# A change to a kernel

A Trainium2 kernel in Tile. Each change is traced through the code before it is run; then its result is given, and at the end why.

## The inputs

From the reference program:

~~~python
kernel_name = 'mk_gnn_resnorm_d2_gnn_r8_4ca959'
~~~

The reference program's inputs, by name, type and shape:

~~~text
x: float32 [1250, 512]
src: int32 [40000]
dst: int32 [40000]
edge_attr_64: float32 [40000, 64]
L0_gnn_ln1_g: float32 [512]
L0_gnn_ln1_b: float32 [512]
L0_gnn_Wl: float32 [512, 512]
L0_gnn_Wr: float32 [512, 512]
L0_gnn_att: float32 [8, 64]
L0_gnn_gat_bias: float32 [512]
L0_gnn_ln2_g: float32 [512]
L0_gnn_ln2_b: float32 [512]
L0_gnn_W1: float32 [512, 2048]
L0_gnn_b1: float32 [2048]
L0_gnn_W2: float32 [2048, 512]
L0_gnn_b2: float32 [512]
L1_gnn_W_e: float32 [64, 512]
L1_gnn_b_e: float32 [512]
L1_gnn_W1: float32 [512, 1024]
L1_gnn_b1: float32 [1024]
L1_gnn_g1: float32 [1024]
L1_gnn_beta1: float32 [1024]
L1_gnn_W2: float32 [1024, 512]
L1_gnn_b2: float32 [512]
L1_gnn_g2: float32 [512]
L1_gnn_beta2: float32 [512]
L1_gnn_eps: float32 []
~~~

## The kernel

This version passes the check below. Parts that the changes do not touch are left out, as marked.

~~~python
from contextlib import ExitStack
import concourse.bass as bass
import concourse.tile as tile
from concourse import mybir
from concourse._compat import with_exitstack
F32 = mybir.dt.float32
BF16 = mybir.dt.bfloat16
I32 = mybir.dt.int32
AF = mybir.ActivationFunctionType
OP = mybir.AluOpType
AX = mybir.AxisListType
PSUM = bass.MemoryType.PSUM
DRAM = bass.MemoryType.DRAM
P = 128
N = 1250
D = 512
HEADS = 8
CH = D // HEADS
E = 40000
ED = 64
FF = 4 * D
KD = D // P
NB = 10
PN = [128] * 9 + [98]
# ... lines 25 to 32 left out
BIG = 1e30
# ... lines 34 to 36 left out
def general_path(ctx, tc, x, src, dst, edge_attr, ln1_g, ln1_b, Wl, Wr, att, gat_bias,
# ... lines 38 to 41 left out
    def after(ins, others, why):
        for o in others:
            tc.add_manual_dep(ins.ins, o.ins.name, sync_dep, reason=why)
    def scatter(table, idx, rows, bound, group, fill):
        s = nc.gpsimd.indirect_dma_start(
            out=table, out_offset=bass.IndirectOffsetOnAxis(ap=idx, axis=0),
            in_=rows, in_offset=None, bounds_check=bound, oob_is_err=False)
        tc.declare_no_dep(s.ins, group=group, reason="rows are unique")
        tc.add_to_no_dep_group(group, s.ins)
        after(s, [fill], "the table is filled first")
        return s
    def gather(rows, table, idx):
        return nc.gpsimd.indirect_dma_start(
            out=rows, out_offset=None, in_=table,
            in_offset=bass.IndirectOffsetOnAxis(ap=idx, axis=0))
    dram = ctx.enter_context(tc.tile_pool(name="dram", bufs=1, space=DRAM))
    xl_t = dram.tile([N, D], F32, name="xl_t")
# ... lines 59 to 62 left out
    xb_t = dram.tile([N, D], F32, name="xb_t")
    agg_t = dram.tile([N, D], F32, name="agg_t")
    aggc_t = dram.tile([NT, D], F32, name="aggc_t")
    const = ctx.enter_context(tc.tile_pool(name="const", bufs=1))
    x_sb = const.tile([P, NB, D], F32, name="x_sb")
    nc.sync.dma_start(x_sb[:, 0:9, :], x[0:1152, :].rearrange("(b p) d -> p b d", p=P))
    nc.sync.dma_start(x_sb[:PN[9], 9, :], x[1152:N, :])
    def row(ap, n, name, pool=const):
        t = pool.tile([P, n], F32, name=name)
        nc.sync.dma_start(t, bass.AP(tensor=ap.tensor, offset=ap.offset, ap=[[0, P], [1, n]]))
        return t
    jp = const.tile([P, P], I32, name="jp")
    nc.gpsimd.iota(jp, pattern=[[1, P]], base=0, channel_multiplier=-1)
    ident = const.tile([P, P], F32, name="ident")
    nc.vector.tensor_scalar(ident, jp, 0.0, None, op0=OP.is_equal)
# ... lines 78 to 87 left out
    ln_eps = const.tile([P, 1], F32, name="ln_eps")
    nc.vector.memset(ln_eps, LN_EPS)
    src_i = const.tile([P, NT], I32, name="src_i")
# ... lines 91 to 93 left out
    first = const.tile([P, 3], F32, name="first")
    att_b = row(att, D, "att_b")
    gatb_b = row(gat_bias, D, "gatb_b")
    ln2g_b = row(ln2_g, D, "ln2g_b")
    ln2b_b = row(ln2_b, D, "ln2b_b")
    b2_b = row(b2, D, "b2_b")
    be_b = row(b_e, D, "be_b")
    eps1 = row(eps, 1, "eps1")
    nc.vector.tensor_scalar(eps1, eps1, 1.0, None, op0=OP.add)
    cols = const.tile([P, 52], F32, name="cols")
    with tc.tile_pool(name="colsp", bufs=1) as cp, tc.tile_pool(name="colsq", bufs=1, space=PSUM) as cq:
        rows = cp.tile([52, P], F32, name="rows")
        at = 0
# ... lines 107 to 109 left out
        pt = cq.tile([P, 52], F32, name="pt")
# ... lines 111 to 114 left out
    def row_stats(pool, mv, b, t):
        st = pool.tile([P, 6], F32, name="st", bufs=3)
        nc.vector.bn_stats(st[:PN[b]], t)
        nc.vector.bn_aggr(mv[:PN[b], b, :], st[:PN[b]])
    def inverse_std(rs, var):
        nc.scalar.activation(rs, var, AF.Sqrt, bias=ln_eps)
        nc.vector.reciprocal(rs, rs)
    with tc.tile_pool(name="fillp", bufs=1) as fp:
# ... lines 123 to 138 left out
        wl = wp.tile([P, KD, D], F32, name="wl")
        nc.sync.dma_start(wl, Wl.rearrange("(k p) d -> p k d", p=P))
        wr = wp.tile([P, KD, D], F32, name="wr")
# ... lines 142 to 144 left out
        sp = s1.enter_context(tc.tile_pool(name="sp", bufs=1))
# ... lines 146 to 195 left out
                    same = sw.tile([EP, EP], BF16, name="same")
# ... lines 197 to 216 left out
        mv = np_.tile([P, NB, 2], F32, name="mv", bufs=1)
# ... lines 218 to 220 left out
        rs = np_.tile([P, NB], F32, name="rs", bufs=1)
# ... lines 222 to 229 left out
            pt = nq.tile([P, KD, P], F32, name="pt1")
            for k in range(KD):
                nc.tensor.transpose(pt[:, k, :pn], h[:pn, k * P:(k + 1) * P], ident[:pn, :pn])
            hT = np_.tile([P, KD, P], F32, name="hT")
            nc.scalar.copy(hT[:, :, :pn], pt[:, :, :pn])
            for w, table in ((wl, xl_t), (wr, xr_t)):
                pm = nq.tile([P, D], F32, name="pm")
                for k in range(KD):
                    nc.tensor.matmul(pm[:pn], hT[:, k, :pn], w[:, k, :], start=(k == 0), stop=(k == KD - 1))
                o = np_.tile([P, D], F32, name="xo", bufs=3)
# ... lines 240 to 244 left out
    w1 = ffw.tile([P, KD, FF], F32, name="w1")
    nc.sync.dma_start(w1, W1.rearrange("(k p) f -> p k f", p=P))
    G = 8
# ... lines 248 to 251 left out
        ep = s2.enter_context(tc.tile_pool(name="ep", bufs=2))
# ... lines 253 to 279 left out
            S = pool.tile([P, 4, P], F32, name="S")
# ... lines 281 to 290 left out
                xr = ep.tile([P, 4, D], F32, name="xr", bufs=3)
# ... lines 292 to 354 left out
    ffx = s23.enter_context(tc.tile_pool(name="ffx", bufs=1))
    w2 = ffx.tile([P, FF // P, D], F32, name="w2")
    nc.sync.dma_start(w2, W2.rearrange("(k p) d -> p k d", p=P))
    x1 = ffx.tile([P, NB, D], F32, name="x1")
    mv = ffx.tile([P, NB, 2], F32, name="mv3")
    nc.vector.memset(mv, 0.0)
    with ExitStack() as s3:
        mp = s3.enter_context(tc.tile_pool(name="mp", bufs=1))
        mw = s3.enter_context(tc.tile_pool(name="mw", bufs=3))
# ... lines 364 to 427 left out
            none = mw.tile([P, 1], F32, name="none")
# ... lines 429 to 437 left out
            den = mw.tile([P, 2, HEADS], F32, name="den")
            nc.vector.tensor_mul(den[:pn, 0, :], w[:pn, 0, :], tb[:pn, D:D + HEADS])
            nc.vector.tensor_mul(den[:pn, 1, :], w[:pn, 1, :], sm[:pn, 0:HEADS])
            rd = mw.tile([P, HEADS], F32, name="rd")
# ... lines 442 to 455 left out
    with ExitStack() as s3:
        mp = s3.enter_context(tc.tile_pool(name="mp2", bufs=1))
        mw = s3.enter_context(tc.tile_pool(name="mw2", bufs=3))
        hp = s3.enter_context(tc.tile_pool(name="hp", bufs=2))
        hq = s3.enter_context(tc.tile_pool(name="hq", bufs=2, space=PSUM))
        rs = mp.tile([P, NB], F32, name="rs3")
        inverse_std(rs, mv[:, :, 1])
        mv2 = mp.tile([P, NB, 2], F32, name="mv4")
        nc.vector.memset(mv2, 0.0)
        for n0, nn in NCH:
# ... lines 466 to 478 left out
            uT = hp.tile([P, FF // P, 512], F32, name="uT", bufs=1)
            for f in range(FF // P):
                pu = hq.tile([P, 512], F32, name="pu", bufs=3)
# ... lines 482 to 488 left out
                py = hq.tile([P, D], F32, name="py")
# ... lines 490 to 499 left out
        for b in range(NB):
# ... lines 501 to 503 left out
            xb = mw.tile([P, D], F32, name="xb")
# ... lines 505 to 507 left out
    vp = ctx.enter_context(tc.tile_pool(name="vp", bufs=1))
# ... lines 509 to 513 left out
    with ExitStack() as s4:
        fp = s4.enter_context(tc.tile_pool(name="fp", bufs=3))
        fq = s4.enter_context(tc.tile_pool(name="fq", bufs=2, space=PSUM))
# ... lines 517 to 519 left out
        for t0 in range(0, NT, 4):
# ... lines 521 to 533 left out
            S = same_dst(fp, fq, t0, n)
            for j in range(n):
                k0 = (j % 2) * ED
# ... lines 537 to 541 left out
            for j in range(n):
                ps = fq.tile([P, D], F32, name="ps5")
# ... lines 544 to 552 left out
    with ExitStack() as s5:
        lp = s5.enter_context(tc.tile_pool(name="lp", bufs=1))
        lw = s5.enter_context(tc.tile_pool(name="lw", bufs=3))
        lq = s5.enter_context(tc.tile_pool(name="lq", bufs=2, space=PSUM))
# ... lines 557 to 560 left out
        hT = lp.tile([P, KD, N], F32, name="hT5")
        agg_read = None
        for b in range(NB):
            pn = PN[b]
            ns = slice(b * P, b * P + pn)
            h = lw.tile([P, D], F32, name="h5")
# ... lines 567 to 578 left out
        def layer(src_t, nk, w, nf, bias, gain, beta, name):
            z = lp.tile([P, nf, N], F32, name=name)
            mv = lp.tile([P, nf, 2], F32, name=name + "mv")
            for f in range(nf):
                st = lw.tile([P, 3, 6], F32, name="st5")
# ... lines 584 to 602 left out
        mv = lp.tile([P, NB, 2], F32, name="mv6")
        nc.vector.memset(mv, 0.0)
        for b in range(NB):
            pn = PN[b]
            pt = lq.tile([P, D], F32, name="pt7", tag="pt6")
            for k in range(KD):
                nc.tensor.transpose(pt[:pn, k * P:(k + 1) * P], z2[:, k, b * P:b * P + pn], ident)
            xv = x_sb[:pn, b, :]
            nc.vector.tensor_add(xv, xv, pt[:pn])
            row_stats(lw, mv, b, xv)
        rs = lp.tile([P, NB], F32, name="rs6")
        inverse_std(rs, mv[:, :, 1])
        for b in range(NB):
            pn = PN[b]
            o = lw.tile([P, D], F32, name="o6")
            nc.vector.tensor_scalar(o[:pn], x_sb[:pn, b, :], mv[:pn, b, 0:1], rs[:pn, b:b + 1],
                                    op0=OP.subtract, op1=OP.mult)
            nc.sync.dma_start(out[b * P:b * P + pn, :], o[:pn])
KB = [56, 40, 37, 35, 33, 32, 31, 29, 27, 25]
# ... lines 622 to 629 stand in the diff
    cut = [k * i // n for i in range(n + 1)]
    return [(a, b - a) for a, b in zip(cut, cut[1:])]
@with_exitstack
def gnn_kernel(ctx, tc, x, src, dst, edge_attr, ln1_g, ln1_b, Wl, Wr, att, gat_bias,
               ln2_g, ln2_b, W1, b1, W2, b2, W_e, b_e, V1, c1, g1, beta1, V2, c2, g2, beta2,
# ... lines 635 to 640 stand in the diff
    def scatter(table, idx, rows, bound, group):
        s = nc.gpsimd.indirect_dma_start(
            out=table, out_offset=bass.IndirectOffsetOnAxis(ap=idx, axis=0),
            in_=rows, in_offset=None, bounds_check=bound, oob_is_err=False)
        tc.declare_no_dep(s.ins, group=group, reason="rows are unique")
        tc.add_to_no_dep_group(group, s.ins)
        return s
    def gather(rows, table, idx):
        return nc.gpsimd.indirect_dma_start(
            out=rows, out_offset=None, in_=table,
            in_offset=bass.IndirectOffsetOnAxis(ap=idx, axis=0))
# ... lines 652 to 657 stand in the diff
        t = pool.tile([P, n], F32, name=name)
        nc.sync.dma_start(t, bass.AP(tensor=ap.tensor, offset=ap.offset, ap=[[0, P], [1, n]]))
        return t
    jp = const.tile([P, P], I32, name="jp")
    nc.gpsimd.iota(jp, pattern=[[1, P]], base=0, channel_multiplier=-1)
    ident = const.tile([P, P], F32, name="ident")
    nc.vector.tensor_scalar(ident, jp, 0.0, None, op0=OP.is_equal)
    ones = const.tile([P, P], F32, name="ones")
    nc.vector.memset(ones, 1.0)
    ln_eps = const.tile([P, 1], F32, name="ln_eps")
    nc.vector.memset(ln_eps, LN_EPS)
    def inverse_std(rs, var):
        nc.scalar.activation(rs, var, AF.Sqrt, bias=ln_eps[:rs.shape[0]])
        nc.vector.reciprocal(rs, rs)
    def row_stats(pool, mv, t):
        st = pool.tile([P, 6], F32, name="st", bufs=3)
        n = t.shape[0]
        nc.vector.bn_stats(st[:n], t)
        nc.vector.bn_aggr(mv, st[:n])
    v_i = const.tile([P, NB], I32, name="v_i")
    v_c = const.tile([P, NB], I32, name="v_c")
    w_i = const.tile([P, NB], I32, name="w_i")
# ... lines 680 to 685 stand in the diff
        d_i = kp.tile([EP, ET], I32, name="d_i")
        nc.sync.dma_start(d_i, dst.rearrange("(p t) -> p t", p=EP))
        d2_i = kp.tile([EP, ET], I32, name="d2_i")
        nc.vector.memset(d2_i, float(1 << 20))
        nc.sync.dma_start(d2_i[0:EP - 1, :], dst[1:1 + (EP - 1) * ET].rearrange("(p t) -> p t", t=ET))
        nc.sync.dma_start(d2_i[EP - 1:EP, 0:ET - 1], dst[None, 1 + (EP - 1) * ET:E])
# ... lines 692 to 706 stand in the diff
            hi_i = hp.tile([EP, ET], I32, name="hi_i")
            nc.vector.tensor_scalar(hi_i, d_i, LOB, None, op0=OP.arith_shift_right)
# ... lines 709 to 719 left out
            pc = kq.tile([HI, LO], F32, name="pc", tag="s")
            for t in range(ET):
                nc.tensor.matmul(pc, oh_hi[:, :, t], oh_lo[:, :, t], start=(t == 0), stop=(t == ET - 1))
# ... lines 723 to 728 stand in the diff
            nc.vector.tensor_copy(cv[:, 1, :], pc)
            base = kp.tile([HI, LO], F32, name="base")
            nc.vector.tensor_tensor_scan(base, cv[:, 1, :], cv[:, 1, :], 0.0, op0=OP.add, op1=OP.max)
            po = kq.tile([HI, 1], F32, name="po", tag="s")
            nc.tensor.matmul(po, upper[:HI, :HI], base[:, LO - 1:LO], start=True, stop=True)
            off = kp.tile([HI, 1], F32, name="off")
            nc.vector.tensor_copy(off, po)
            nc.vector.scalar_tensor_tensor(cv[:, 0, :], base, off, cv[:, 1, :], op0=OP.add, op1=OP.subtract)
# ... lines 737 to 743 stand in the diff
        nc.vector.memset(mv, 0.0)
        for b in range(NB):
# ... lines 746 to 785 stand in the diff
            for j in range(2):
                nc.tensor.matmul(pl[32 * q:32 * q + 32, j, :], cv[:, j, :], hsel[:, q, :], start=True, stop=True)
        rec = kp.tile([P, NB, 4], F32, name="rec")
        nc.vector.memset(rec, 0.0)
        nc.vector.tensor_copy(rec[:, :, 0:2], pl.rearrange("p j b -> p b j"))
        nid = kp.tile([P, NB], F32, name="nid")
# ... lines 792 to 794 left out
        key = kp.tile([P, NB], F32, name="key")
        nc.vector.tensor_scalar(key, rec[:, :, 1], 127.0, 2048.0, op0=OP.min, op1=OP.mult)
        nc.vector.tensor_sub(key, key, nid)
        kd = kp.tile([P, NB, P], F32, name="kd")
        nc.vector.tensor_mul(kd, ident[:, None, :].to_broadcast([P, NB, P]),
                             key[:, :, None].to_broadcast([P, NB, P]))
        pk = kq.tile([P, NB, P], F32, name="pk")
        for b0 in range(0, NB, 4):
            b1_ = min(b0 + 4, NB)
            nc.tensor.matmul(pk[:, b0:b1_, :], ones, kd[:, b0:b1_, :], start=True, stop=True)
        rank = kp.tile([P, NB], F32, name="rank")
        junk = kp.tile([P, NB * P], F32, name="junk")
        for b in range(NB):
            nc.vector.tensor_scalar(junk, pk.rearrange("p b n -> p (b n)"), key[:, b:b + 1], None,
                                    op0=OP.is_gt, op1=OP.add, accum_out=rank[:, b:b + 1])
# ... lines 810 to 815 stand in the diff
        kb = kp.tile([P, NB], F32, name="kb")
        for b in range(NB):
            nc.vector.memset(kb[:, b:b + 1], float(KB[b]))
        first = kp.tile([P, NB], F32, name="first")
        nc.vector.tensor_scalar(first, kb, -1.0, float(E), op0=OP.mult, op1=OP.add)
        nc.vector.tensor_tensor(first, first, so[:, :, 0], op=OP.min)
        nc.vector.tensor_copy(w_i, first)
        nc.vector.tensor_copy(v_i, so[:, :, 2])
        nc.vector.tensor_scalar(v_c, so[:, :, 2], float(N - 1), None, op0=OP.min)
        skip = kp.tile([P, NB], F32, name="skip")
        nc.vector.tensor_sub(skip, so[:, :, 0], first)
        s_n = kp.tile([P, KS], I32, name="s_n")
        src_v = src.rearrange("(e o) -> e o", o=1)
        for b in range(NB):
            gather(s_n[:, KO[b]:KO[b] + KB[b]], src_v, w_i[:, b:b + 1])
# ... lines 831 to 843 left out
        nc.vector.tensor_scalar(src_i, s_f, float(N), None, op0=OP.add)
# ... lines 845 to 854 left out
        nc.vector.tensor_reduce(bad1, pb, axis=AX.X, op=OP.max)
        nc.vector.tensor_scalar(flag, bad1, 1.0, None, op0=OP.min)
        project()
    def short_path():
        with ExitStack() as sa:
            fast = sa.enter_context(tc.tile_pool(name="fast", bufs=1))
            fdram = sa.enter_context(tc.tile_pool(name="fdram", bufs=1, space=DRAM))
            xb_t = fdram.tile([N + 1, D], F32, name="xb_t")
            x_out = fast.tile([P, NB, D], F32, name="x_out")
            be_b = row(b_e, D, "be_b", fast)
            eps1 = row(eps, 1, "eps1", fast)
            nc.vector.tensor_scalar(eps1, eps1, 1.0, None, op0=OP.add)
            with ExitStack() as s1:
                attention(s1, xb_t, x_out, be_b)
            with ExitStack() as s2:
                second(s2, xb_t, x_out, eps1)
# ... lines 871 to 1058 stand in the diff
        nc.sync.dma_start(v1, V1.rearrange("(k p) f -> p k f", p=P))
        v2 = vp.tile([P, 2 * KD, D], F32, name="v2")
        nc.sync.dma_start(v2, V2.rearrange("(k p) d -> p k d", p=P))
# ... lines 1062 to 1065 left out
        hT = vp.tile([P, KD, N], F32, name="hT5")
        z1 = vp.tile([P, 2 * KD, N], F32, name="z1")
        st1 = vp.tile([P, 2 * KD, 3, 6], F32, name="st1")
        lw = s2.enter_context(tc.tile_pool(name="lw2", bufs=2))
        lq = s2.enter_context(tc.tile_pool(name="lq2", bufs=1, space=PSUM))
        def dense(pz, src_t, nk, w, f, i):
            n0, nn = NCH[i]
# ... lines 1073 to 1075 left out
        def first_dense(i):
            n0, nn = NCH[i]
# ... lines 1078 to 1083 left out
        with ExitStack() as s3:
            xp_ = s3.enter_context(tc.tile_pool(name="xsp", bufs=5))
            ep = s3.enter_context(tc.tile_pool(name="ep", bufs=2))
            eq = s3.enter_context(tc.tile_pool(name="eq", bufs=2, space=PSUM))
            hq = s3.enter_context(tc.tile_pool(name="hq", bufs=1, space=PSUM))
# ... lines 1089 to 1110 left out
            def edges(b, at0, cn, eaT, pd):
                for d0 in range(0, cn, 4):
                    dn = min(4, cn - d0)
                    xs = xp_.tile([P, 4, D], F32, name="xs")
                    for j in range(dn):
                        at = at0 + d0 + j
                        gather(xs[:, j, :], xb_t, src_i[:, at:at + 1])
                    for j in range(0, dn, 2):
# ... lines 1119 to 1124 left out
                        xv = xs[:, j:j + m, :]
                        nc.vector.tensor_add(xv, xv, pe[:, :m, :])
# ... lines 1127 to 1133 stand in the diff
                pt = hq.tile([P, KD, P], F32, name="pt6", tag="pt5")
                for k in range(KD):
                    nc.tensor.transpose(pt[:, k, :], h[:, k * P:(k + 1) * P], ident)
                nc.scalar.copy(hT[:, :, b * P:b * P + pn], pt[:, :, :pn])
            units = [(b, e0, en, c0, min(8, en - c0)) for b in range(NB) for e0, en in parts(KB[b], 28)
                     for c0 in range(0, en, 8)]
            work, at = None, 0
            eaT = turn(*units[0])
            for n, (b, e0, en, c0, cn) in enumerate(units):
                if e0 == 0 and c0 == 0:
                    pd = hq.tile([P, 2, D], F32, name="pd")
                    nc.vector.memset(pd, 0.0)
                ahead = turn(*units[n + 1]) if n + 1 < len(units) else None
                for _ in edges(b, KO[b] + e0 + c0, cn, eaT, pd):
                    if work is not None and next(work, 0) == 0:
                        work = None
                eaT = ahead
                if e0 + c0 + cn == KB[b]:
                    finish(b, pd)
                    if b in (3, 7, 9):
                        for _ in work or ():
                            pass
                        work = first_dense(at)
# ... lines 1157 to 1159 left out
        lp = s2.enter_context(tc.tile_pool(name="lp", bufs=1))
# ... lines 1161 to 1177 left out
        st2 = lp.tile([P, KD, 3, 6], F32, name="st2")
# ... lines 1179 to 1190 left out
        def add_back(f):
            for n0, nn in NCH:
                pt = tq.tile([P, 4, P], F32, name="pt7", tag="pz2")
                blocks = range(n0 // P, (n0 + nn + P - 1) // P)
# ... lines 1195 to 1198 left out
                xv = x_out[:, full[0]:full[0] + nb, f * P:(f + 1) * P]
                nc.vector.tensor_add(xv, xv, pt[:, :nb, :])
                for b in blocks:
                    pn = PN[b]
                    if pn < P:
                        xv = x_out[:pn, b, f * P:(f + 1) * P]
# ... lines 1205 to 1211 left out
        mv = lp.tile([P, NB, 2], F32, name="mv6")
# ... lines 1213 to 1215 left out
        rs = lp.tile([P, NB], F32, name="rs6")
# ... lines 1217 to 1226 left out
    args = (x, src, dst, edge_attr, ln1_g, ln1_b, Wl, Wr, att, gat_bias, ln2_g, ln2_b, W1, b1, W2, b2,
# ... lines 1228 to 1237 left out
def kernel(**inputs):
# ... lines 1239 to 1244 left out
    arrays, args = {}, []
    for name in _INS:
# ... lines 1247 to 1250 left out
        args.append(nc.dram_tensor(f"in_{name}_dram", a.shape, _mybir.dt.from_np(a.dtype), kind="ExternalInput").ap())
# ... lines 1252 to 1256 left out
~~~

## The check

Each version is built for the chip and then run in the instruction-level simulator with its race detector on. The run must end, and the outputs must be finite and agree with the reference within bounds. A version can fail by a data race, a semaphore race, a deadlock, NaN or inf, wrong values, a read of memory that it has not written, or a refusal by the build. The simulator fills memory that was never written with NaN and refuses most reads of bytes that still belong to an earlier tile. Tile gives a tile its slot at its first write; tiles of one tag take their slots in the order in which the code first writes them, while other ready work may be reordered; a deadlock over slots is found when the kernel is built.

## Change 1, to the kernel above

~~~diff
--- before.py
+++ after.py
@@ -622,8 +622,11 @@
 KO = [sum(KB[:b]) for b in range(NB)]
 KS = sum(KB)
 NP = NB * P
-XW = D + HEADS
-CN, GB = 4, 7
+CX = CH + 1
+XW = HEADS * CX
+CN, GB = 5, 6
+GN = 20
+ORDER = range(NB - 1, -1, -1)
 NEG = 1e38
 def parts(k, most):
     n = -(-k // most)
@@ -635,6 +638,7 @@
                eps, out):
     nc = tc.nc
     sync_dep = mybir.DependencyInfo(mybir.DependencyClass.Sync, mybir.DependencyReason.DATA)
+    no_sync = mybir.DependencyInfo(mybir.DependencyClass.NoSync, mybir.DependencyReason.DATA)
     def after(ins, others, why):
         for o in others:
             tc.add_manual_dep(ins.ins, o.ins.name, sync_dep, reason=why)
@@ -652,6 +656,7 @@
     dram = ctx.enter_context(tc.tile_pool(name="dram", bufs=1, space=DRAM))
     xl_t = dram.tile([N + 1, XW], F32, name="xl_t")
     hn_t = dram.tile([N, D], F32, name="hn_t")
+    xx_t = dram.tile([N, 2 * D], F32, name="xx_t")
     tab_t = dram.tile([NP, 4], F32, name="tab_t")
     const = ctx.enter_context(tc.tile_pool(name="const", bufs=1))
     def row(ap, n, name, pool=const):
@@ -680,6 +685,7 @@
     src_i = const.tile([P, KS], I32, name="src_i")
     flag = const.tile([1, 1], I32, name="flag")
     cols = const.tile([P, 68], F32, name="cols")
+    ncols = const.tile([P, 2 * KD], F32, name="ncols")
     with ExitStack() as s0:
         kp = s0.enter_context(tc.tile_pool(name="kp", bufs=1))
         kq = s0.enter_context(tc.tile_pool(name="kq", bufs=1, space=PSUM))
@@ -692,15 +698,17 @@
         x_sb = kp.tile([P, NB, D], F32, name="x_sb")
         nc.sync.dma_start(x_sb[:, 0:9, :], x[0:1152, :].rearrange("(b p) d -> p b d", p=P))
         nc.sync.dma_start(x_sb[:PN[9], 9, :], x[1152:N, :])
-        wl = kp.tile([P, KD, XW], F32, name="wl")
+        wl = kp.tile([P, KD, D + HEADS], F32, name="wl")
         nc.sync.dma_start(wl[:, :, 0:D], Wl.rearrange("(k p) d -> p k d", p=P))
-        att_k = row(att, D, "att_k", kp)
+        att_b = row(att, D, "att_b", kp)
         rows = kp.tile([68, P], F32, name="rows")
         at = 0
         for v, n in ((b1, 16), (c1, 8), (g1, 8), (beta1, 8), (c2, 4), (g2, 4), (beta2, 4),
                      (ln1_g, 4), (ln1_b, 4), (ln2_g, 4), (ln2_b, 4)):
             nc.sync.dma_start(rows[at:at + n, :], v.rearrange("(k p) -> k p", p=P))
             at += n
+        gatb_b = row(gat_bias, D, "gatb_b", kp)
+        b2_b = row(b2, D, "b2_b", kp)
         with ExitStack() as s1:
             hp = s1.enter_context(tc.tile_pool(name="hp", bufs=1))
             lo_i = hp.tile([EP, ET], I32, name="lo_i")
@@ -723,6 +731,7 @@
             pt = kq.tile([P, 68], F32, name="pt", tag="s")
             nc.tensor.transpose(pt, rows, ident[:68, :68])
             nc.scalar.copy(cols, pt)
+            nc.scalar.mul(ncols, cols[:, 52:60], -1.0)
             upper = kp.tile([P, P], F32, name="upper")
             nc.vector.tensor_scalar(upper, jp, 0.0, None, op0=OP.is_gt)
             cv = kp.tile([HI, 2, LO], F32, name="cv")
@@ -737,7 +746,7 @@
         lw = s0.enter_context(tc.tile_pool(name="lw", bufs=2))
         lq = s0.enter_context(tc.tile_pool(name="lq", bufs=2, space=PSUM))
         prod = kp.tile([P, KD, D], F32, name="prod")
-        nc.gpsimd.tensor_mul(prod, wl[:, :, 0:D], att_k[:, None, :].to_broadcast([P, KD, D]))
+        nc.gpsimd.tensor_mul(prod, wl[:, :, 0:D], att_b[:, None, :].to_broadcast([P, KD, D]))
         nc.vector.tensor_reduce(wl[:, :, D:], prod.rearrange("p k (h c) -> p k h c", c=CH), axis=AX.X, op=OP.add)
         nc.vector.tensor_scalar(wl[:, :, D:], wl[:, :, D:], 0.2, None, op0=OP.mult)
         mv = lw.tile([P, NB, 2], F32, name="mv", bufs=1)
@@ -746,40 +755,41 @@
             row_stats(lw, mv[:PN[b], b, :], x_sb[:PN[b], b, :])
         rs = lw.tile([P, NB], F32, name="rs", bufs=1)
         inverse_std(rs, mv[:, :, 1])
+        hn = kp.tile([P, NB, D], F32, name="hn")
         for b in range(NB):
             pn = PN[b]
-            nc.vector.tensor_scalar(x_sb[:pn, b, :], x_sb[:pn, b, :], mv[:pn, b, 0:1], rs[:pn, b:b + 1],
+            nc.vector.tensor_scalar(hn[:pn, b, :], x_sb[:pn, b, :], mv[:pn, b, 0:1], rs[:pn, b:b + 1],
                                     op0=OP.subtract, op1=OP.mult)
-            nc.sync.dma_start(hn_t[b * P:b * P + pn, :], x_sb[:pn, b, :])
+            nc.sync.dma_start(hn_t[b * P:b * P + pn, :], hn[:pn, b, :])
         def project():
             hT = kp.tile([P, KD, N], F32, name="hT")
-            zero = kp.tile([1, XW], F32, name="zero")
-            nc.vector.memset(zero[:, 0:D], 0.0)
-            nc.vector.memset(zero[:, D:], -BIG)
-            nc.sync.dma_start(xl_t[N:N + 1, :], zero)
+            zero = kp.tile([1, HEADS, CX], F32, name="zero")
+            nc.vector.memset(zero, 0.0)
+            nc.vector.memset(zero[:, :, CH:], -BIG)
+            nc.sync.dma_start(xl_t[N:N + 1, :], zero.rearrange("p h c -> p (h c)"))
             for n0, nn in NCH:
                 blocks = range(n0 // P, (n0 + nn + P - 1) // P)
                 for k in range(KD):
                     pt = lq.tile([P, 512], F32, name="pt1")
                     for b in blocks:
                         pn = PN[b]
-                        nc.tensor.transpose(pt[:, b * P - n0:b * P - n0 + pn], x_sb[:pn, b, k * P:(k + 1) * P],
+                        nc.tensor.transpose(pt[:, b * P - n0:b * P - n0 + pn], hn[:pn, b, k * P:(k + 1) * P],
                                             ident[:pn, :pn])
                     nc.scalar.activation(hT[:, k, n0:n0 + nn], pt[:, :nn], AF.Identity,
                                          scale=cols[:, 52 + k:53 + k], bias=cols[:, 56 + k:57 + k])
                 for b in blocks:
                     pn = PN[b]
                     ns = slice(b * P, b * P + pn)
-                    o = lw.tile([P, XW], F32, name="xo", bufs=3)
+                    o = lw.tile([P, HEADS, CX], F32, name="xo", bufs=3)
                     pm = lq.tile([P, D], F32, name="pm", bufs=1)
-                    ps = kq.tile([P, HEADS], F32, name="ps", tag="s")
+                    ps = lq.tile([P, HEADS], F32, name="ps", bufs=1)
                     for k in range(KD):
                         nc.tensor.matmul(pm[:pn], hT[:, k, ns], wl[:, k, 0:D], start=(k == 0), stop=(k == KD - 1))
                     for k in range(KD):
                         nc.tensor.matmul(ps[:pn], hT[:, k, ns], wl[:, k, D:], start=(k == 0), stop=(k == KD - 1))
-                    nc.scalar.copy(o[:pn, 0:D], pm[:pn])
-                    nc.scalar.copy(o[:pn, D:], ps[:pn])
-                    nc.sync.dma_start(xl_t[ns, :], o[:pn])
+                    nc.scalar.copy(o[:pn, :, 0:CH], pm[:pn].rearrange("p (h c) -> p h c", c=CH))
+                    nc.scalar.copy(o[:pn, :, CH], ps[:pn])
+                    nc.sync.dma_start(xl_t[ns, :], o[:pn].rearrange("p h c -> p (h c)"))
         pl = kq.tile([P, 2, NB], F32, name="pl", tag="s")
         hsel = ident[0:HI, 0:HI].rearrange("p (b q) -> p q b", q=4)
         for q in range(4):
@@ -810,6 +820,15 @@
         rank_i = kp.tile([P, NB], I32, name="rank_i")
         nc.vector.tensor_copy(rank_i, rank)
         puts = [scatter(tab_t, rank_i[:, b:b + 1], rec[:, b, :], NP - 1, "tab") for b in range(NB)]
+        xx = kp.tile([P, NB, D], F32, name="xx")
+        for j, (o, vec) in enumerate(((xx, gatb_b), (x_sb, b2_b))):
+            for b0, b1_ in ((0, 3), (3, 6), (6, 9), (9, 10)):
+                pn = PN[b0]
+                nc.vector.tensor_tensor(o[:pn, b0:b1_, :], x_sb[:pn, b0:b1_, :],
+                                        vec[:pn, None, :].to_broadcast([pn, b1_ - b0, D]), op=OP.add)
+            cs = slice(j * D, j * D + D)
+            nc.sync.dma_start(xx_t[0:1152, cs].rearrange("(b p) d -> p b d", p=P), o[:, 0:9, :])
+            nc.sync.dma_start(xx_t[1152:N, cs], o[:PN[9], 9, :])
         so = kp.tile([P, NB, 4], F32, name="so")
         ld = nc.sync.dma_start(so, tab_t.rearrange("(b p) w -> p b w", p=P))
         after(ld, puts, "all nodes are placed")
@@ -871,188 +890,257 @@
     def attention(s1, xb_t, x_out, be_b):
         ap = s1.enter_context(tc.tile_pool(name="ap", bufs=1))
         gp = s1.enter_context(tc.tile_pool(name="gp", bufs=GB))
-        zp = s1.enter_context(tc.tile_pool(name="zp", bufs=1))
         sp = s1.enter_context(tc.tile_pool(name="sp", bufs=3))
-        bp = s1.enter_context(tc.tile_pool(name="bp", bufs=2))
-        aq = s1.enter_context(tc.tile_pool(name="aq", bufs=2, space=PSUM))
-        att_b = row(att, D, "att_b", ap)
-        gatb_b = row(gat_bias, D, "gatb_b", ap)
-        b2_b = row(b2, D, "b2_b", ap)
+        bp = s1.enter_context(tc.tile_pool(name="bp", bufs=1))
+        aq = s1.enter_context(tc.tile_pool(name="aq", bufs=1, space=PSUM))
+        last = {}
+        def inorder(engine):
+            class Kept:
+                def __getattr__(self, name):
+                    def call(*args, **kw):
+                        ins = getattr(engine, name)(*args, **kw)
+                        if engine in last:
+                            tc.add_manual_dep(ins.ins, last[engine].ins.name, no_sync, reason="order of the program")
+                        last[engine] = ins
+                        return ins
+                    return call
+            return Kept()
+        V, A, T, G = (inorder(e) for e in (nc.vector, nc.scalar, nc.tensor, nc.gpsimd))
+        def get(rows, table, idx):
+            return G.indirect_dma_start(out=rows, out_offset=None, in_=table,
+                                        in_offset=bass.IndirectOffsetOnAxis(ap=idx, axis=0))
+        def heads(t):
+            return t.rearrange("p (h c) -> p h c", c=CH)
+        wr = ap.tile([P, KD, D], F32, name="wr")
+        nc.sync.dma_start(wr, Wr.rearrange("(k p) d -> p k d", p=P))
+        att_b = bp.tile([P, D], F32, name="att_b", tag="t")
+        nc.sync.dma_start(att_b, bass.AP(tensor=att.tensor, offset=att.offset, ap=[[0, P], [1, D]]))
         none = ap.tile([1, D], F32, name="none")
-        nc.vector.memset(none, -NEG)
+        V.memset(none, -NEG)
         nc.sync.dma_start(xb_t[N:N + 1, :], none)
         low = ap.tile([P, HEADS], F32, name="low")
-        nc.vector.memset(low, -0.1 * BIG)
-        wr = ap.tile([P, KD, D], F32, name="wr")
-        nc.sync.dma_start(wr, Wr.rearrange("(k p) d -> p k d", p=P))
+        V.memset(low, -0.1 * BIG)
         w1 = ap.tile([P, KD, FF], F32, name="w1")
         w2 = ap.tile([P, FF // P, D], F32, name="w2")
+        nxr = aq.tile([P, 2, 512], F32, name="nxr").rearrange("p a b -> p (a b)")[:, 0:XW]
+        patt = aq.tile([P, 2, 512], F32, name="patt").rearrange("p a b -> p (a b)")[:, 0:XW]
+        nxr3 = nxr.rearrange("p (h c) -> p h c", c=CX)
+        V.memset(nxr3[:, :, CH:], -NEG)
+        patt3 = patt.rearrange("p (h c) -> p h c", c=CX)
+        V.memset(patt3[:, :, CH:], 1.0)
+        A.mul(patt3[:, :, 0:CH], heads(att_b), 0.8)
         def load_ffn(ins):
             for k in range(KD):
                 after(nc.sync.dma_start(w1[:, k, :], W1[k * P:(k + 1) * P, :]), [ins], "behind the first gathers")
             for f in range(0, FF // P, 4):
                 after(nc.sync.dma_start(w2[:, f:f + 4, :], W2[f * P:(f + 4) * P, :].rearrange("(f p) d -> p f d", p=P)),
                       [ins], "behind the first gathers")
-        def heads(t):
-            return t.rearrange("p (h c) -> p h c", c=CH)
-        def prepare(b):
-            xp = bp.tile([P, D], F32, name="xp")
-            gather(xp, x, v_c[:, b:b + 1])
-            nc.gpsimd.tensor_add(xp, xp, gatb_b)
+        def rows_of(b):
             xn = bp.tile([P, D], F32, name="xn")
-            gather(xn, hn_t, v_c[:, b:b + 1])
-            pt = aq.tile([P, KD, P], F32, name="pt1", tag="pu")
+            get(xn, hn_t, v_c[:, b:b + 1])
+            xx = bp.tile([P, 2 * D], F32, name="xx", bufs=3)
+            get(xx, xx_t, v_c[:, b:b + 1])
+            return dict(b=b, xn=xn, xx=xx)
+        def xr_of(blk):
+            pt = aq.tile([P, KD, P], F32, name="pt1", tag="pu", bufs=2)
             for k in range(KD):
-                nc.tensor.transpose(pt[:, k, :], xn[:, k * P:(k + 1) * P], ident)
-            xT = bp.tile([P, KD, P], F32, name="xT", bufs=1)
+                T.transpose(pt[:, k, :], blk["xn"][:, k * P:(k + 1) * P], ident)
+            xT = bp.tile([P, KD, P], F32, name="xT")
             for k in range(KD):
-                nc.scalar.activation(xT[:, k, :], pt[:, k, :], AF.Identity,
-                                     scale=cols[:, 52 + k:53 + k], bias=cols[:, 56 + k:57 + k])
-            pxr = aq.tile([P, D], F32, name="pxr")
+                A.activation(xT[:, k, :], pt[:, k, :], AF.Identity,
+                             scale=ncols[:, k:k + 1], bias=ncols[:, KD + k:KD + k + 1])
+            pm = aq.tile([P, D], F32, name="pm", tag="pu", bufs=2)
             for k in range(KD):
-                nc.tensor.matmul(pxr, xT[:, k, :], wr[:, k, :], start=(k == 0), stop=(k == KD - 1))
-            return xp, pxr
-        def gat():
-            ready = prepare(0)
-            merge = None
-            for b in range(NB):
-                xp, pxr = ready
-                acc = bp.tile([P, D], F32, name="acc", bufs=3)
-                cuts = parts(KB[b], 16)
-                state = dict(m=low, den=None)
-                for k0, n in cuts:
-                    S = sp.tile([P, 17, HEADS], F32, name="S")
-                    lin = sp.tile([P, 16, HEADS], F32, name="lin")
-                    chunks = []
-                    for c0, cn in parts(n, CN):
-                        xg = gp.tile([P, CN, XW], F32, name="xg")
-                        for j in range(cn):
-                            at = KO[b] + k0 + c0 + j
-                            gather(xg[:, j, :], xl_t, src_i[:, at:at + 1])
-                        z = zp.tile([P, CN, D], F32, name="z")
-                        zn = z[:, :cn, :]
-                        nc.vector.tensor_tensor(zn, xg[:, :cn, 0:D], pxr[:, None, :].to_broadcast([P, cn, D]),
-                                                op=OP.add)
-                        nc.vector.scalar_tensor_tensor(zn, zn, 0.0, att_b[:, None, :].to_broadcast([P, cn, D]),
-                                                       op0=OP.max, op1=OP.mult)
-                        nc.vector.tensor_reduce(S[:, c0:c0 + cn, :].rearrange("p n h -> p (n h)"),
-                                                zn.rearrange("p n (h c) -> p (n h) c", c=CH), axis=AX.X, op=OP.add)
-                        nc.scalar.copy(lin[:, c0:c0 + cn, :], xg[:, :cn, D:])
-                        chunks.append((c0, cn, xg))
-                        yield
-                    if k0 + n == KB[b] and b + 1 < NB:
-                        ready = prepare(b + 1)
-                    m_old = state["m"]
-                    m = sp.tile([P, HEADS], F32, name="m")
-                    nc.vector.scalar_tensor_tensor(S[:, :n, :], S[:, :n, :], 0.8, lin[:, :n, :],
-                                                   op0=OP.mult, op1=OP.add)
-                    nc.vector.tensor_reduce(m, S[:, :n, :].rearrange("p n h -> p h n"), axis=AX.X, op=OP.max)
-                    nc.vector.tensor_tensor(m, m, m_old, op=OP.max)
-                    nc.vector.tensor_copy(S[:, n, :], m_old)
-                    state["m"] = m
-                    w = sp.tile([P, 17, HEADS], F32, name="w")
-                    nc.vector.tensor_tensor(S[:, :n + 1, :], S[:, :n + 1, :],
-                                            m[:, None, :].to_broadcast([P, n + 1, HEADS]), op=OP.subtract)
-                    nc.scalar.activation(w[:, :n + 1, :], S[:, :n + 1, :], AF.Exp)
-                    if merge:
-                        merge()
-                    gd = sp.tile([P, HEADS], F32, name="gd")
-                    nc.vector.tensor_reduce(gd, w[:, :n, :].rearrange("p n h -> p h n"), axis=AX.X, op=OP.add)
-                    pacc = aq.tile([P, D], F32, name="pacc")
-                    for c0, cn, xg in chunks:
-                        xv = xg[:, :cn, 0:D].rearrange("p n (h c) -> p n h c", c=CH)
-                        nc.vector.tensor_mul(xv, xv, w[:, c0:c0 + cn, :, None].to_broadcast([P, cn, HEADS, CH]))
-                        for j in range(cn):
-                            nc.tensor.matmul(pacc, ident, xg[:, j, 0:D], start=(c0 + j == 0), stop=(c0 + j == n - 1))
-                    def merge(b=b, acc=acc, pacc=pacc, gd=gd, r=w[:, n, :], state=state, first=(k0 == 0),
-                              last=(k0 + n == KB[b]), xp=xp):
-                        if first:
-                            state["den"] = gd
-                            ins = nc.scalar.copy(acc, pacc)
-                            if b == 0:
-                                load_ffn(ins)
-                        else:
-                            nc.vector.tensor_mul(heads(acc), heads(acc), r[:, :, None].to_broadcast([P, HEADS, CH]))
-                            nc.vector.tensor_add(acc, acc, pacc)
-                            den = sp.tile([P, HEADS], F32, name="den")
-                            nc.vector.tensor_mul(den, state["den"], r)
-                            nc.vector.tensor_add(den, den, gd)
-                            state["den"] = den
-                        if last:
-                            rd = sp.tile([P, HEADS], F32, name="rd")
-                            nc.vector.tensor_scalar(rd, state["den"], 1e-16, None, op0=OP.add)
-                            nc.vector.reciprocal(rd, rd)
-                            nc.vector.tensor_mul(heads(acc), heads(acc), rd[:, :, None].to_broadcast([P, HEADS, CH]))
-                            nc.vector.tensor_add(acc, acc, xp)
-                            done.append((b, acc))
-                    yield
-            merge()
-        def norm(mv, t, o):
-            row_stats(sp, mv, t)
-            rs = sp.tile([P, 1], F32, name="rs")
-            inverse_std(rs, mv[:, 1:2])
-            nc.vector.tensor_scalar(o, t, mv[:, 0:1], rs, op0=OP.subtract, op1=OP.mult)
-        def ffn(blocks):
-            nn = len(blocks) * P
-            hT = bp.tile([P, KD, 2 * P], F32, name="hT", bufs=1)
-            ys = []
-            for i, (b, x1) in enumerate(blocks):
-                yb = bp.tile([P, D], F32, name="yb")
-                gather(yb, x, v_c[:, b:b + 1])
-                nc.gpsimd.tensor_add(yb, yb, b2_b)
-                ys.append(yb)
-                h = bp.tile([P, D], F32, name="h")
-                norm(sp.tile([P, 2], F32, name="mv2"), x1, h)
-                pt = aq.tile([P, KD, P], F32, name="pt2", tag="pu")
-                for k in range(KD):
-                    nc.tensor.transpose(pt[:, k, :], h[:, k * P:(k + 1) * P], ident)
-                for k in range(KD):
-                    nc.scalar.activation(hT[:, k, i * P:(i + 1) * P], pt[:, k, :], AF.Identity,
-                                         scale=cols[:, 60 + k:61 + k], bias=cols[:, 64 + k:65 + k])
-            yield
-            py = [aq.tile([P, D], F32, name="py") for _ in blocks]
-            last = None
-            for f in range(FF // P + 1):
-                if f < FF // P:
-                    pu = aq.tile([P, 2 * P], F32, name="pu", tag="pu")
+                T.matmul(pm, xT[:, k, :], wr[:, k, :], start=(k == 0), stop=(k == KD - 1))
+            blk["xr"] = bp.tile([P, D], F32, name="xr")
+            A.copy(blk["xr"], pm)
+        def ffn(blk):
+            b, x1 = blk["b"], blk["acc"]
+            def norm(t, o):
+                mv = sp.tile([P, 2], F32, name="mv2")
+                st = sp.tile([P, 6], F32, name="st2")
+                V.bn_stats(st, t)
+                V.bn_aggr(mv, st)
+                rs = sp.tile([P, 1], F32, name="rs")
+                A.activation(rs, mv[:, 1:2], AF.Sqrt, bias=ln_eps)
+                yield True
+                V.reciprocal(rs, rs)
+                V.tensor_scalar(o, t, mv[:, 0:1], rs, op0=OP.subtract, op1=OP.mult)
+            h = bp.tile([P, D], F32, name="h", bufs=2)
+            yield from norm(x1, h)
+            pt = aq.tile([P, KD, P], F32, name="pt2", tag="pu", bufs=2)
+            for k in range(KD):
+                T.transpose(pt[:, k, :], h[:, k * P:(k + 1) * P], ident)
+            hT = bp.tile([P, KD, P], F32, name="hT")
+            for k in range(KD):
+                A.activation(hT[:, k, :], pt[:, k, :], AF.Identity,
+                             scale=cols[:, 60 + k:61 + k], bias=cols[:, 64 + k:65 + k])
+            py = aq.tile([P, D], F32, name="py")
+            nf = FF // P
+            uTs = []
+            for f in range(nf + 2):
+                if f < nf:
+                    pu = aq.tile([P, P], F32, name="pu", tag="pu", bufs=2)
                     for k in range(KD):
-                        nc.tensor.matmul(pu[:, :nn], w1[:, k, f * P:(f + 1) * P], hT[:, k, :nn],
-                                         start=(k == 0), stop=(k == KD - 1))
-                    uT = bp.tile([P, 2 * P], F32, name="uT", bufs=3)
-                    nc.scalar.activation(uT[:, :nn], pu[:, :nn], AF.Gelu, bias=cols[:, f:f + 1])
-                if last is not None:
-                    for i in range(len(blocks)):
-                        nc.tensor.matmul(py[i], last[:, i * P:(i + 1) * P], w2[:, f - 1, :],
-                                         start=(f == 1), stop=(f == FF // P))
-                last = uT
-                yield
-            for i, (b, x1) in enumerate(blocks):
-                yb = ys[i]
-                nc.vector.tensor_add(yb, yb, x1)
-                nc.vector.tensor_add(yb, yb, py[i])
-                norm(sp.tile([P, 2], F32, name="mv3"), yb, x_out[:, b, :])
-                xb = bp.tile([P, D], F32, name="xb", tag="h")
-                nc.vector.tensor_add(xb, x_out[:, b, :], be_b)
-                scatter(xb_t, v_i[:, b:b + 1], xb, N - 1, "xb")
-            yield
-        done, at, work = [], 0, None
-        groups = [2, 2, 2, 2, 1, 1]
-        for _ in gat():
-            for _ in range(2 if len(done) >= 8 else 1):
-                if work is not None and next(work, 0) == 0:
-                    work = None
-                if work is None and groups and len(done) >= at + groups[0]:
-                    n = groups.pop(0)
-                    work = ffn(done[at:at + n])
-                    at += n
-        while work is not None or groups:
-            if work is None:
-                n = groups.pop(0)
-                work = ffn(done[at:at + n])
-                at += n
-            for _ in work:
-                pass
-            work = None
+                        T.matmul(pu, w1[:, k, f * P:(f + 1) * P], hT[:, k, :], start=(k == 0), stop=(k == KD - 1))
+                    uT = bp.tile([P, P], F32, name="uT", bufs=4)
+                    A.activation(uT, pu, AF.Gelu, bias=cols[:, f:f + 1])
+                    uTs.append(uT)
+                if f >= 2:
+                    T.matmul(py, uTs[f - 2], w2[:, f - 2, :], start=(f == 2), stop=(f == nf + 1))
+                yield False
+            y = blk["xx"][:, D:]
+            V.tensor_add(y, y, x1)
+            yield True
+            V.tensor_add(y, y, py)
+            yield from norm(y, x_out[:, b, :])
+            xb = bp.tile([P, D], F32, name="xb", tag="h", bufs=2)
+            V.tensor_add(xb, x_out[:, b, :], be_b)
+            late.append((b, xb))
+        def flush():
+            while late:
+                b, xb = late.pop(0)
+                s = G.indirect_dma_start(
+                    out=xb_t, out_offset=bass.IndirectOffsetOnAxis(ap=v_i[:, b:b + 1], axis=0),
+                    in_=xb, in_offset=None, bounds_check=N - 1, oob_is_err=False)
+                tc.declare_no_dep(s.ins, group="xb", reason="rows are unique")
+                tc.add_to_no_dep_group("xb", s.ins)
+        late, done, going = [], [], []
+        def advance(parts_):
+            for _ in range(parts_):
+                if not going and done:
+                    going.append(ffn(done.pop(0)))
+                if not going:
+                    return
+                try:
+                    if next(going[0]):
+                        return
+                except StopIteration:
+                    going.pop()
+        def scores(g, c):
+            c0, cn = g["cuts"][c]
+            xg = gp.tile([P, CN, XW], F32, name="xg")
+            for j in range(cn):
+                at = KO[g["b"]] + g["k0"] + c0 + j
+                get(xg[:, j, :], xl_t, src_i[:, at:at + 1])
+            z = ap.tile([P, CN, XW], F32, name="z")
+            zn = z[:, :cn, :]
+            V.tensor_tensor(zn, xg[:, :cn, :], nxr[:, None, :].to_broadcast([P, cn, XW]), op=OP.max)
+            V.tensor_tensor(zn, zn, patt[:, None, :].to_broadcast([P, cn, XW]), op=OP.mult)
+            V.tensor_reduce(g["S"][:, c0:c0 + cn, :].rearrange("p n h -> p (n h)"),
+                            zn.rearrange("p n (h c) -> p (n h) c", c=CX), axis=AX.X, op=OP.add)
+            g["xg"].append(xg)
+        def softmax(g):
+            n, S, blk = g["n"], g["S"], g["blk"]
+            m_old = blk["m"]
+            m = sp.tile([P, HEADS], F32, name="m")
+            V.tensor_reduce(m, S[:, :n, :].rearrange("p n h -> p h n"), axis=AX.X, op=OP.max)
+            V.tensor_tensor(m, m, m_old, op=OP.max)
+            V.tensor_copy(S[:, n, :], m_old)
+            blk["m"] = m
+            g["w"] = w = sp.tile([P, GN + 1, HEADS], F32, name="w")
+            V.tensor_tensor(S[:, :n + 1, :], S[:, :n + 1, :], m[:, None, :].to_broadcast([P, n + 1, HEADS]),
+                            op=OP.subtract)
+            A.activation(w[:, :n + 1, :], S[:, :n + 1, :], AF.Exp)
+        def by_act(g, j):
+            c = [i for i, (c0, cn) in enumerate(g["cuts"]) if c0 <= j < c0 + cn][0]
+            xg = g["xg"][c]
+            for h in range(HEADS):
+                xv = xg[:, j - g["cuts"][c][0], h * CX:h * CX + CH]
+                A.activation(xv, xv, AF.Copy, scale=g["w"][:, j, h:h + 1])
+        def add_up(g, j, c):
+            xv = g["xg"][c][:, j - g["cuts"][c][0], :].rearrange("p (h c) -> p h c", c=CX)[:, :, 0:CH]
+            T.matmul(g["pacc"].rearrange("p (h c) -> p h c", c=CH), ident, xv, start=(j == 0), stop=(j == g["n"] - 1))
+        def weigh(g):
+            w, n = g["w"], g["n"]
+            g["gd"] = gd = sp.tile([P, HEADS], F32, name="gd")
+            V.tensor_reduce(gd, w[:, :n, :].rearrange("p n h -> p h n"), axis=AX.X, op=OP.add)
+            g["pacc"] = aq.tile([P, D], F32, name="pacc")
+            mine = n - g["act"]
+            for c, (c0, cn) in enumerate(g["cuts"]):
+                k = min(cn, mine - c0)
+                if k > 0:
+                    xv = g["xg"][c][:, :k, :].rearrange("p n (h c) -> p n h c", c=CX)[:, :, :, 0:CH]
+                    V.tensor_mul(xv, xv, w[:, c0:c0 + k, :, None].to_broadcast([P, k, HEADS, CH]))
+                for j in range(c0, c0 + cn):
+                    if j >= mine:
+                        if j >= mine + 2:
+                            by_act(g, j)
+                        if (j - mine) % 2:
+                            advance(1)
+                    add_up(g, j, c)
+        def merge(g):
+            blk, r, gd, pacc = g["blk"], g["w"][:, g["n"], :], g["gd"], g["pacc"]
+            if g["first"]:
+                blk["den"] = gd
+                blk["acc"] = bp.tile([P, D], F32, name="acc", bufs=2)
+                ins = A.copy(blk["acc"], pacc)
+                if g["b"] == ORDER[0]:
+                    load_ffn(ins)
+                return
+            acc = blk["acc"]
+            den = sp.tile([P, HEADS], F32, name="den")
+            V.tensor_mul(den, blk["den"], r)
+            V.tensor_add(den, den, gd)
+            blk["den"] = den
+            if not g["last"]:
+                V.tensor_mul(heads(acc), heads(acc), r[:, :, None].to_broadcast([P, HEADS, CH]))
+                V.tensor_add(acc, acc, pacc)
+                return
+            rd = sp.tile([P, 2, HEADS], F32, name="rd")
+            V.tensor_scalar(rd[:, 0, :], den, 1e-16, None, op0=OP.add)
+            V.reciprocal(rd[:, 0, :], rd[:, 0, :])
+            V.tensor_mul(rd[:, 1, :], rd[:, 0, :], r)
+            t = bp.tile([P, D], F32, name="t")
+            V.tensor_mul(heads(acc), heads(acc), rd[:, 1, :, None].to_broadcast([P, HEADS, CH]))
+            V.tensor_mul(heads(t), heads(pacc), rd[:, 0, :, None].to_broadcast([P, HEADS, CH]))
+            V.tensor_add(acc, acc, blk["xx"][:, 0:D])
+            V.tensor_add(acc, acc, t)
+            done.append(blk)
+        groups = []
+        for b in ORDER:
+            cuts = parts(KB[b], GN)
+            for k0, n in cuts:
+                groups.append(dict(b=b, k0=k0, n=n, first=(k0 == 0), last=(k0 + n == KB[b]), cuts=parts(n, CN),
+                                   act=n * 3 // 10, xg=[]))
+        blk = rows_of(ORDER[0])
+        xr_of(blk)
+        A.copy(nxr3[:, :, 0:CH], heads(blk["xr"]))
+        weighing = merging = ahead = None
+        for i, g in enumerate(groups):
+            if g["first"]:
+                if i:
+                    blk = ahead
+                blk["m"] = low
+            g["blk"] = blk
+            g["S"] = sp.tile([P, GN + 1, HEADS], F32, name="S")
+            for c in range(len(g["cuts"])):
+                scores(g, c)
+                if c == 0:
+                    if g["last"] and i + 1 < len(groups):
+                        ahead = rows_of(groups[i + 1]["b"])
+                    advance(2)
+                    if merging:
+                        merge(merging)
+                    if weighing:
+                        weigh(weighing)
+                    merging = weighing
+                    flush()
+                if c == 1 and ahead and g["last"]:
+                    xr_of(ahead)
+                advance(2)
+            if g["last"] and ahead:
+                A.copy(nxr3[:, :, 0:CH], heads(ahead["xr"]))
+            softmax(g)
+            for j in range(g["n"] - g["act"], g["n"])[:2]:
+                by_act(g, j)
+            weighing = g
+        merge(merging)
+        weigh(weighing)
+        merge(weighing)
+        while going or done:
+            advance(1)
+        flush()
     def second(s2, xb_t, x_out, eps1):
         vp = s2.enter_context(tc.tile_pool(name="vp", bufs=1))
         v1 = vp.tile([P, KD, 2 * D], F32, name="v1")
@@ -1127,7 +1215,7 @@
                         nc.vector.scalar_tensor_tensor(pd[:, :m, :], xv, 0.0, pd[:, :m, :], op0=OP.max, op1=OP.add)
                     yield
             def finish(b, pd):
-                h = ep.tile([P, D], F32, name="h5")
+                h = ep.tile([P, D], F32, name="h5", bufs=1)
                 nc.vector.scalar_tensor_tensor(h, x_out[:, b, :], eps1, pd[:, 0, :], op0=OP.mult, op1=OP.add)
                 nc.vector.tensor_add(h, h, pd[:, 1, :])
                 pn = PN[b]
~~~

### Trace

1. Hunks in order.
   - Constants: `CX` = 65, `XW` = 520, `CN` = 5, `GB` = 6, `GN` = 20, `ORDER` = 9..0.
   - `no_sync` dependency; DRAM `xx_t`; const `ncols`.
   - s0: `wl` keeps 520 columns, `att_k` becomes `att_b`, and `gatb_b`, `b2_b`, `hn`, `xx` join `kp`. `ps` moves from tag "s" to `lq`. `xl_t` rows become 8 x (64 + 1).
   - `attention` is rewritten: wrappers V, A, T, G; PSUM `nxr`, `patt`, `pu`, `py`, `pacc`; SBUF `xg`, `z`, `xn`, `xx` (bufs=3), `acc` (bufs=2), `h` (bufs=2); an `ffn` generator driven by `advance`.
   - `finish`: `h5` gets bufs=1.

2. Mathematics. Is max(xl, -xr) a valid replacement? max(xl, -xr) = max(xl + xr, 0) - xr. The subtracted term, weighted by 0.8 att, is constant per destination and head, so softmax cancels it. `ncols` negates both scale and bias, and the copy into `nxr3` gives -xr. Column 64 is max(s, -1e38) * 1.0 = s. The padding row gives -1e30 against `low` at -1e29, so exp gives 0. This closes.

3. PSUM in `attention`. `nxr` and `patt` are 4096 bytes, 2 banks each; `pu` 2, `py` 1, `pacc` 1: 8 of 8. Each Vector instruction in `scores` has one PSUM tensor input (`nxr`, then `patt`), as the Trainium skill's PSUM page requires. In s0 the printed tiles make "s" 1, `pk` 3, `pt1` 2, `pm` 1, `ps` 1 = 8; other tiles may lie in the left-out lines, so nothing is concluded there.

4. SBUF in `attention`, each tile rounded to 32 bytes.
   - const 3520; `fast` 20480 + 2048 + 32 = 22560.
   - `ap`: 8192 + 2048 + 32 + 32768 + 32768 + 10400 = 86208.
   - `gp`: 6 x 10400 = 62400.
   - `bp`: 2048 (t) + 2048 (xn) + 12288 (xx) + 2048 + 2048 + 4096 (h) + 2048 + 2048 (uT) + 4096 (acc) = 32768.
   - `sp`: 2016 + 2016 + 8 small tags of 768 in all = 4800.
   - It fits by about 550 bytes.

5. Who writes `xx_t` before `get(xx, xx_t, ...)`? Rows 0 to 1151 and 1152 to 1249 are stored for both halves of the columns in s0. Indices come from `v_c`, at most N - 1. Closed.

6. What do the wrappers impose? `tc.add_manual_dep(ins.ins, last[engine].ins.name, no_sync, ...)` chains every V, A, T and G instruction to its predecessor on that engine. All gathers here go through `G`. A blocked G instruction therefore holds back every later gather, and likewise for V. Slot waits have to be tested against these chains.

7. The groups. `parts(KB[b], 20)` gives b9: 12, 13; b8: 13, 14; b7: 14, 15; b6: 15, 16; b5: 16, 16; and so on. Numbered 0 to 9 these have 3, 3, 3, 3, 3, 3, 3, 4, 4, 4 chunks of at most 5. Iteration i merges group i - 2 and weighs group i - 1. `xg`: at most 4 old chunks plus 1 new are live when `weigh` runs, under 6. `pacc`: `merge` precedes `weigh`, so one slot is enough.

8. The `ffn` generator takes 22 calls of `next`: call 1 yields True; 2 to 19 yield False; 20 (`V.tensor_add(y, y, x1)`) and 21 yield True; 22 runs the last `V.tensor_scalar(o, t, ...)`, which reads `y`, and ends. `y = blk["xx"][:, D:]`, so the `xx` slot is released only after call 22. A True ends its `advance`.

9. Progress, with `weigh` calling `advance(1)` act // 2 times.
   - Iteration 3: b9 is done; weigh 1; chunks 2-3, 4-5, 6-7.
   - Iteration 4: first advance 8-9; weigh 10, 11; chunks 12-17.
   - Iteration 5: first 18-19; b8 is done; weigh 20, 21; after chunk 0: 22, then b8's call 1; then 2-3, 4-5.
   - Iteration 6: first 6-7; weigh 8, 9; chunks 10-15.
   - Iteration 7: first 16-17; weigh 18, 19; after chunk 0: 20; after chunk 1: 21; after chunk 2: 22.

10. `acc` with two slots: b7's is first written in iteration 6, after b9's call 20 in iteration 5. b6's comes in iteration 8, after b8's call 20 in iteration 7. Tag `h`: `xb` of b9 is flushed in iteration 6, before `xb` of b8 at its call 22. Both close.

11. `xx` with three slots: first writes are b9 (before the loop), b8 (iteration 1), b7 (3), b6 (5), b5 (7), each in `rows_of`, called when c == 0 after `scores(g, 0)`. Does b6's gather in iteration 5 hang? It waits for b9's call 22, later in program text. V's path to that call crosses only `merge`, `weigh` and calls 20 and 21, on data gathered earlier, chunk 0 included. No later G instruction is needed, so this wait ends.

12. Does b5's gather in iteration 7 end likewise? The three slots hold b8, b7 and b6. b7 only becomes `done` in this iteration and b6 later, so b8's must be released first, by its call 22. That call comes after chunk 2. V therefore first has to run `V.tensor_tensor(zn, xg[:, :cn, :], nxr...)` of chunks 1 and 2. Those read `xg` rows from `get(xg[:, j, :], xl_t, ...)`, which stand behind `get(xx, xx_t, ...)` of b5 in the G chain.

13. The cycle: G's gather of `xx` for b5 waits for b8's slot. The slot waits for V's final norm of b8. That waits in V order for the scores of chunk 1 of group 7, which wait for gathers chained behind the first gather. Could another order escape? The no-sync edges forbid both reorderings, and tiles of one tag are first written in code order. The cycle stands on every schedule.

14. `h5` with bufs=1 only serialises `finish`: the transposes read it before the next block writes. No fault.

15. Weighing: mathematics, banks and bytes close; the three-slot `xx` against the G and V chains does not. The forecast is a slot deadlock, found at the build.

Verdict before the run: it deadlocks (chance of passing: 8 in 100).

### Result

The version deadlocked.

~~~text
DeadlockException: Deadlock detected!
Tile xx_2271 (needed by I-2274, InstDMACopy from kernel.py::901) is waiting for a slot of tag 'xx' (without tag= or offset=, a tile's tag is its name) of pool 'bp' (bufs=3); all of that tag's slots are held by xx_1187, xx_1432, xx_1846.
If the tiles on a line above must be live at the same time, raise bufs= for their tag or give some of them another tag.
  line 1341, in kernel: with _tile.TileContext(nc) as tc:
~~~

## Trying a fix

Steps 12 and 13 found it: `xx_2271`, needed by `I-2274`, is the b5 tile of tag `xx` in pool `bp`; `xx_1187`, `xx_1432` and `xx_1846` are those of b8, b7 and b6 and fill `bufs=3`. A fourth slot needs 4096 bytes, against about 550 free, so the gather moves.

~~~diff
--- before.py
+++ after.py
@@ -939,7 +939,5 @@
             xn = bp.tile([P, D], F32, name="xn")
             get(xn, hn_t, v_c[:, b:b + 1])
-            xx = bp.tile([P, 2 * D], F32, name="xx", bufs=3)
-            get(xx, xx_t, v_c[:, b:b + 1])
-            return dict(b=b, xn=xn, xx=xx)
+            return dict(b=b, xn=xn)
         def xr_of(blk):
             pt = aq.tile([P, KD, P], F32, name="pt1", tag="pu", bufs=2)
@@ -1113,4 +1111,6 @@
                     blk = ahead
                 blk["m"] = low
+                blk["xx"] = bp.tile([P, 2 * D], F32, name="xx", bufs=3)
+                get(blk["xx"], xx_t, v_c[:, g["b"]:g["b"] + 1])
             g["blk"] = blk
             g["S"] = sp.tile([P, GN + 1, HEADS], F32, name="S")
~~~

The b5 gather now opens iteration 8, after b8's call 22 in iteration 7. Recounted for later blocks, call 22 of the block three before falls in the preceding iteration each time, b3's for b0 in iteration 17 included. The first read of `xx`, in the last merge, stays later than its gather, and no bytes are added. What remains is a fault hidden by the deadlock, in left-out lines or in values. Chance of passing: 83 in 100.

The patched version passed the check.

The pass confirms that a later gather of `xx` ends the slot deadlock. The patched version was not run on a chip. The patch cures the fault for the check with `bufs=3` and both chains kept. It gives up the early fetch: the gather now stands ahead of its own block's first chunk. The block's last group might be another place; that was not tried. Which block each tile id belongs to is inferred by count, not printed.

## Why change 1 failed

A tile waits at its first write until a slot of its tag is free, and program text fixes the order on an engine chained by `inorder`. The last reader of at least one of the tag's slots must therefore not depend on gathers that follow the waiting one.

Before the change no `no_sync` edges tied these instructions, and the gathers of `x` went into separate tiles, `xp` in `prepare` and `yb` in `ffn`.

On a chip. The build stops while the instructions are being ordered, so no program exists and nothing reaches a chip.

The trace in hindsight. Steps 12 and 13 decided it: b8's release falls behind chunks 1 and 2 of group 7, whose gathers follow the `xx` request. The recount of step 9 agrees at every call, including calls 16 to 22 in iteration 7.

Step 4 is false in one count: "8 small tags of 768 in all". There are seven (`m`, `mv2`, `st2`, `rs`, `gd`, `den`, `rd`): six of 32 bytes and one of 64, times three, 768. Its sum of 212256 stands. Step 3 is false where it gives each Vector instruction in `scores` one PSUM tensor input: the `V.tensor_reduce` reads only `zn`, in SBUF. The limit of one is kept all the same.

The trace named no second fault, and the run showed none. Step 3 left the s0 banks open because of omitted lines; the patched version leaves s0 unchanged, and it passed.

To carry over. When a change chains every instruction of an engine in program order, find for each tile of a tag with fixed bufs the last reader of the tile it must replace. Check that this reader does not stand behind work that waits on instructions chained after the new tile's first write.
